# A change to a kernel

A Trainium2 kernel in Tile for eight cores. Each change is traced through the code before it is run; then its result is given, and at the end why.

## The inputs

From the reference program:

~~~python
kernel_name = 'mk_seq_preln_d1_jaxref_r8_23317b'
~~~

The reference program's inputs, by name, type and shape, before any split over the cores:

~~~text
L0_attn_hidden_states: bfloat16 [8, 256, 256]
L0_attn_Wq: bfloat16 [256, 256]
L0_attn_Wk: bfloat16 [256, 256]
L0_attn_Wv: bfloat16 [256, 256]
L0_attn_Wo: bfloat16 [256, 256]
L0_ffn_router_gate: bfloat16 [8, 256]
L0_ffn_expert_gate_up: bfloat16 [8, 256, 256]
L0_ffn_expert_down: bfloat16 [8, 128, 256]
~~~

## The kernel

This version passes the check below. Lines that stand in the diff are not repeated here, as marked.

~~~python
import numpy as np
import ml_dtypes
from concourse import mybir, bass
from concourse.libnrt import PhysicalAddress, get_dma_mask_from_physical, logical_to_physical_core_id
F32 = mybir.dt.float32
BF = mybir.dt.bfloat16
HF = mybir.dt.float16
I32 = mybir.dt.int32
A = mybir.AluOpType
AF = mybir.ActivationFunctionType
# ... lines 11 to 50 stand in the diff
    q = np.arange(256)
    out = np.zeros((128, 4 + 256), np.float32)
    out[:, 0] = 0.25 * (par == 0)
    out[:, 1] = 0.25 * (par == 1)
    out[:, 2] = -1.0 * (par == 0)
    out[:, 3] = -1.0 * (par == 1)
    out[:, 4:] = (1.0 / (q // 32 + 1 + 1e-6))[None, :]
    return out
def kernel(tc, ins, outs):
    nc = tc.nc
    V, S, T, G = nc.vector, nc.scalar, nc.tensor, nc.gpsimd
    ET = mybir.EngineType
    x_d = ins["L0_attn_hidden_states"]
    out = outs[0]
    cb_d = nc.inline_tensor(_consts(), name="cb_tab")
    cs_d = nc.inline_tensor(_safe_consts(), name="cs_tab")
    cf_d = nc.inline_tensor(_fconsts(), name="cf_tab")
    NCB = cb_d.shape[1]
    with (
        tc.sbuf_pool(name="sb", bufs=1) as sb,
        tc.psum_pool(name="ps", bufs=1) as ps,
        tc.manual_schedule(engines={ET.PE, ET.Activation, ET.DVE, ET.Pool}),
    ):
        def sct(shape=(128, 512), dt=F32, n="sc"):
            return ps.tile(list(shape), dt, name=n, tag="sc", bufs=8)
        def sbt(name, shape, dt=F32):
            return sb.tile([128] + list(shape), dt, name=name)
        S.preload_act_table_set("natural_log_exp_and_others")
        x = sbt("x", [2, 256], BF)
        cb = sbt("cb", [NCB], BF)
        cf = sbt("cf", [260])
        W = {n: sbt(n, [2, 256], BF) for n in ("Wq", "Wk", "Wv", "Wo")}
        def ldw(e, n):
            e.dma_start(out=W[n][:], in_=ins["L0_attn_" + n].rearrange("(c p) d -> p c d", p=128))
        nc.sync.dma_start(out=x[:], in_=x_d[0].rearrange("(t p) d -> p t d", p=128))
        nc.scalar.dma_start(out=cb[:, 0:256], in_=cb_d[:, 0:256])
        ldw(nc.sync, "Wk")
        ldw(nc.scalar, "Wq")
        ldw(nc.sync, "Wv")
        nc.sync.dma_start(out=cf[:], in_=cf_d[:, :])
        nc.sync.dma_start(out=cb[:, 256:], in_=cb_d[:, 256:])
        ldw(nc.sync, "Wo")
        wr = sb.tile([8, 256], BF, name="wr")
        nc.sync.dma_start(out=wr[:], in_=ins["L0_ffn_router_gate"][:, :])
        gu = sbt("gu", [8, 2, 256], BF)
        gud = ins["L0_ffn_expert_gate_up"].rearrange("e (c p) f -> p e c f", p=128)
        dn = sbt("dn", [8, 256], BF)
        for i in range(2):
# ... lines 99 to 110 stand in the diff
        V.memset(one[:], 1.0)
        def fill(n, tile):
            for _ in range(n):
                T.matmul(tile[:], z[:, 0:128], z[:], start=True, stop=True)
        pz = sct((128, 4, 128), n="x11")
        fill(7, pz)
        shift = sbt("shift", [1])
        G.memset(shift[:], SHIFT)
        mhalf = sbt("mhalf", [1])
# ... lines 120 to 127 stand in the diff
            p = wp[n] = sct((128, 2, 256), BF)
# ... lines 129 to 134 stand in the diff
            if split:
                o_ = WT[n][:].rearrange("p t c (g e) -> p (c g) t e", g=4)
                i_ = p[:].rearrange("p c (g t e) -> p (c g) t e", g=4, t=2)
# ... lines 138 to 160 stand in the diff
        kb = sbt("kb", [2, 2, 2, 128], HF)
        krm = sbt("krm", [2, 2, 8])
        kr = sbt("kr", [2, 8])
        v = [sbt(f"v{t}", [16, 16], HF) for t in range(2)]
        def norm1(t):
# ... lines 166 to 181 stand in the diff
                for c in range(2):
                    T.matmul(p[:, m, :], WT[n][:, m, c, :], src[:, c, :], start=c == 0, stop=c == 1)
            return p
        def values(t):
            p = sct((128, 256))
            for c in range(2):
                T.matmul(p[:], xTp[t][:, c, :], WT["Wv"][:, c].rearrange("p o e -> p (o e)"), start=c == 0, stop=c == 1)
# ... lines 189 to 196 stand in the diff
            )
        def kbound(t, eng):
            eng.tensor_copy(
                kb[:, t].rearrange("p r m (j k) -> p (r m j) k", j=4),
                krm[:, t].rearrange("p r m -> p (r m)")[:, :, None].broadcast_to([128, 16, 32]),
            )
        def qmask(t, r, pq):
# ... lines 204 to 216 stand in the diff
        def rows(g):
            return slice(32 * g, 32 * g + 32)
        def masked(qt, kt, g):
            return (qt, kt) == (0, 0) or (qt, kt) == (1, 1) and g > 1
        def mask_mm():
            p = sct((128, 4, 128))
            T.matmul(p[:], I, MASK[:, None, :].broadcast_to([128, 4, 128]), start=True, stop=False)
            return p
        def scores(qt, kt, gs):
            ss = {g: P.get(("s", qt, kt, g)) or (mask_mm() if masked(qt, kt, g) else sct((128, 4, 128))) for g in gs}
            for i in range(4):
                for g in gs:
                    T.matmul(ss[g][:, i, :], kT[rows(g), kt, i // 2, :], qm[rows(g), qt, i % 2, i // 2, :], start=not masked(qt, kt, g) and i == 0, stop=False)
            for i in range(4):
                for g in gs:
                    T.matmul(ss[g][:, i, :], kb[rows(g), kt, i % 2, i // 2, :], aq[rows(g), qt, i // 2, :], start=False, stop=i == 3)
            return ss
        def exps(qt, kt, g, s_):
            if masked(qt, kt, g):
                S.activation(E[4 * (qt + kt) + g][:], s_[:], AF.Exp)
            else:
                S.activation(E[4 * (qt + kt) + g][:], s_[:], AF.Exp, bias=shift[:])
# ... lines 239 to 274 stand in the diff
        ys = [sbt(f"y{t}", [256], BF) for t in range(2)]
        xT2 = [sbt(f"xT2{t}", [2, 128], HF) for t in range(2)]
        B = [sbt(f"B{t}", [8, 128], HF) for t in range(2)]
        h2 = [sbt(f"h2{t}", [8, 128], HF) for t in range(2)]
        rt = [(sbt(f"mxr{t}", [8]), sbt(f"nm{t}", [1]), sbt(f"th{t}", [8]), sbt(f"mk{t}", [8]), sbt(f"scr{t}", [8], HF)) for t in range(2)]
        ln2 = [bn(f"f{t}", [0]) for t in range(2)]
        hh = [[(sbt(f"sg{t}{q}", [4, 128], HF), sbt(f"h1{t}{q}", [4, 128], HF)) for q in range(2)] for t in range(2)]
# ... lines 282 to 289 stand in the diff
            st, mv, r = ln2[t]
            V.bn_aggr(mv[:, 0], st[:, 0])
        def add_eps(t):
            st, mv, r = ln2[t]
            V.tensor_scalar(r[:], mv[:, :, 1], 1e-5, None, A.add)
        def neg_mean(t):
            V.tensor_scalar(mh[t][:], ln2[t][1][:, 0, 0:1], -1.0, None, A.mult)
        def rstd(t):
            r = ln2[t][2]
            G.tensor_tensor(r[:], r[:], mhalf[:], A.pow)
        def diag(t):
            V.tensor_scalar(dg[t][:], I, ln2[t][2][:, 0:1], None, A.mult)
        def xpose2(t, p=None):
            p = sct((128, 2, 128))[:] if p is None else p
            for c in range(2):
                T.matmul(p[:, c, :], x1h[t][:, c * 128 : c * 128 + 128], dg[t][:], start=True, stop=False)
                T.matmul(p[:, c, :], mh[t][:, 0:1].broadcast_to([128, 128]), dg[t][:], start=False, stop=True)
            return p
        def logits(t, pl=None):
            pl = sct((128, 8))[:] if pl is None else pl
            for c in range(2):
                T.matmul(pl, xT2[t][:, c, :], WT["r"][:, c, :], start=c == 0, stop=c == 1)
            return pl
        def top2(t, pl):
            mx, nm, th, mk, sc = rt[t]
            V.max(mx[:], pl)
        def middle(t):
            mx, nm, th, mk, sc = rt[t]
            V.tensor_scalar(nm[:], mx[:, 0:1], mx[:, 1:2], -0.5, A.add, A.mult)
        def tanh(t, pl):
            mx, nm, th, mk, sc = rt[t]
            S.activation(th[:], pl, AF.Tanh, bias=nm[:])
        def keep(t, pl):
            mx, nm, th, mk, sc = rt[t]
            V.tensor_scalar(mk[:], pl, mx[:, 1:2], None, A.is_ge)
        def share(t):
            mx, nm, th, mk, sc = rt[t]
            V.scalar_tensor_tensor(sc[:], th[:], 1.0, mk[:], A.add, A.mult)
        def weights(t, q, pb=None):
            pb = sct((128, 4, 128)) if pb is None else pb
            for e in range(4):
                T.matmul(pb[:, e, :], rt[t][4][:, 4 * q + e : 4 * q + e + 1].broadcast_to([128, 128]), HALF, start=True, stop=True)
            return pb
        def wevac(t, q, pb):
            S.copy(B[t][:, 4 * q : 4 * q + 4], pb[:])
        def gate_up(t, q, s_, p=None):
            p = sct((128, 4, 128)) if p is None else p
            for i in range(4):
                for c in range(2):
                    T.matmul(p[:, i, :], gu[:, 4 * q + i, c, s_::2], xT2[t][:, c, :], start=c == 0, stop=c == 1)
            return p
        def silu(t, q, p):
            S.activation(hh[t][q][0][:], p[:], AF.Silu)
        def glu(t, q, p):
            sg, h1 = hh[t][q]
            V.tensor_tensor(h1[:], p[:], sg[:], A.mult)
        def prescale(t, q):
            sg = hh[t][q][0]
            G.tensor_tensor(sg[:], sg[:], B[t][:, 4 * q : 4 * q + 4], A.mult)
        def glu_scaled(t, q, p):
            V.tensor_tensor(h2[t][:, 4 * q : 4 * q + 4], p[:], hh[t][q][0][:], A.mult)
        def scale(t, q):
            V.tensor_tensor(h2[t][:, 4 * q : 4 * q + 4], hh[t][q][1][:], B[t][:, 4 * q : 4 * q + 4], A.mult)
# ... lines 353 to 376 stand in the diff
                G.tensor_copy(
                    qbd[rows(g), :, 2 * g : 2 * g + 2, :].rearrange("p t r q -> p r t q"), qm[rows(g), qt]
                )
            for kt in range(qt + 1):
                diag = kt == qt
                for g in range(4):
                    for r in range(2):
                        G.tensor_scalar(kbd[rows(g), :, 2 * g + r, :], kT[rows(g), kt], cf[rows(g), r : r + 1], None, A.mult)
                V.tensor_tensor(kv[:], qm[:, qt, 0], qm[:, qt, 1], A.add)
                V.tensor_scalar(kv[:], kv[:], 4.0, None, A.mult)
                for t in range(2):
                    for half in range(2):
                        T.matmul(p[:], kv[:, t, :], kbd[:, t, 4 * half : 4 * half + 4, :], start=True, stop=True)
                        mo = mx[:].rearrange("p (a t r) j -> p t a r j", t=2, r=2)[:, t, 2 * half : 2 * half + 2]
                        for a_ in range(2):
                            pa = p[:, 2 * a_ : 2 * a_ + 2, :]
                            if diag:
                                V.tensor_tensor(sm[:, 0:2], pa, MASKD[:, None, :].broadcast_to([128, 2, 128]), A.add)
                                pa = sm[:, 0:2]
                            V.tensor_reduce(mo[:, a_], pa.rearrange("p h (j k) -> p h j k", j=4), X, A.max)
                T.matmul(p[0:64, 0, :], mx[:].rearrange("p h j -> p (h j)"), I, start=True, stop=True)
                V.tensor_copy(mT[0:64], p[0:64, 0, :])
                V.tensor_tensor(
                    mbd[0:64], mT[0:64][:, None, :].broadcast_to([64, 16, 128]), delta[:, :, None].broadcast_to([64, 16, 128]), A.mult
                )
                for t in range(2):
                    for half in range(2):
                        T.matmul(p[:], kT[:, kt, t, :], qbd[:, t, 4 * half : 4 * half + 4, :], start=True, stop=False)
                        mb = mbd[0:64].rearrange("p (a t r) q -> p t a r q", t=2, r=2)[:, t, 2 * half : 2 * half + 2]
                        T.matmul(p[:], ind[0:64], mb, start=False, stop=True)
                        src = p[:]
                        if diag:
                            V.tensor_tensor(sm[:, 0:4], p[:], MASKT[:, None, :].broadcast_to([128, 4, 128]), A.add)
# ... lines 410 to 437 stand in the diff
        big = sbt("big", [128], BF)
# ... lines 439 to 445 stand in the diff
            T.matmul(pf[:], cnt[:, qt : qt + 1], one[:, 0:1], start=True, stop=True)
            V.tensor_copy(fi[qt][:], pf[:])
        def is_bad(qt):
            return nc.values_load(fi[qt][0:1, 0:1], min_val=0, max_val=128, skip_runtime_bounds_check_because="a count of at most 128 ones")
        cctx = tc.collective(replica_groups=[list(range(8))], shared_outs=[every[0][:], every[1][:]], sems=2)
        cc = cctx.__enter__()
        def to_rank0(arm, r):
            first = arm.logical - arm.logical % 8
            src, dst = (logical_to_physical_core_id(first + i, arm.node_id_4) for i in (r, 0))
            return PhysicalAddress.from_phys(dst, node_id=arm.node_id_4), get_dma_mask_from_physical(src, dst)
        def send(t):
            for arm in tc.SwitchCoreId([ET.Pool]):
                r = arm.logical % 8
                pa, mask = to_rank0(arm, r)
                cc.remote_dma(
                    every[t][:, r], ys[t][:], remote_sem=cc.sems[t], pid=pa.pnc, routing_id=pa.rid, dma_engine_mask=mask
                )
        def store(t):
            for arm in tc.SwitchCoreId([ET.Pool, ET.SP]):
                if arm.logical % 8 == 0:
                    cc.wait_inc(cc.sems[t], sum(to_rank0(arm, r)[1].bit_count() for r in range(8)), acquire=[every[t][:]])
                    nc.sync.dma_start(out=out[:, t * 128 : t * 128 + 128, :].rearrange("r p f -> p r f"), in_=every[t][:])
# ... lines 468 to 493 stand in the diff
            "IF0": branch0,
        }
        def group(key, f):
            for g, s_ in f.items():
                P["s", key // 10, key % 10, g] = s_
        ops["s10"] = lambda: group(10, scores(1, 0, (0, 1, 2, 3)))
        ops["s10a"] = lambda: group(10, scores(1, 0, (0, 1)))
        ops["s10b"] = lambda: group(10, scores(1, 0, (2, 3)))
        ops["s11a"] = lambda: group(11, scores(1, 1, (0, 1)))
        ops["s11b"] = lambda: group(11, scores(1, 1, (2, 3)))
        for qt, kt in ((0, 0), (1, 0), (1, 1)):
# ... lines 505 to 518 stand in the diff
            ops["na" + n] = lambda t=t: V.bn_aggr(ln1[1][:, t], ln1[0][:, t])
            ops["ln" + n] = lambda t=t: S.activation(ln1[2][:, t : t + 1], ln1[1][:, t, 1:2], AF.Ln, bias=eps[:])
# ... lines 521 to 545 stand in the diff
            ops["mh" + n] = lambda t=t: neg_mean(t)
# ... lines 547 to 560 stand in the diff
                m = f"{t}{q}"
                for kt in range(t + 1):
                    ops[f"mm{m}{kt}"] = lambda a=(t, q, kt): merge_part(*a)
                ops["gg" + m] = lambda a=(t, q): put(("g", *a), gate_up(*a, 0))
                ops["gu" + m] = lambda a=(t, q): put(("u", *a), gate_up(*a, 1))
                ops["sg" + m] = lambda a=(t, q): silu(*a, P[("g", *a)])
                ops["w" + m] = lambda a=(t, q): put(("w", *a), weights(*a))
                ops["b" + m] = lambda a=(t, q): wevac(*a, P[("w", *a)])
                ops["ps" + m] = lambda a=(t, q): prescale(*a)
                ops["gs" + m] = lambda a=(t, q): glu_scaled(*a, P[("u", *a)])
                ops["gl" + m] = lambda a=(t, q): glu(*a, P[("u", *a)])
# ... lines 572 to 593 stand in the diff
            top2(1, pl)
            middle(1)
            tanh(1, pl)
            keep(1, pl)
            share(1)
            for q in range(2):
                wevac(1, q, weights(1, q, tc_))
                silu(1, q, gate_up(1, q, 0, ta))
# ... lines 602 to 608 stand in the diff
~~~

## The check

Each version is built for the chip and then run in the instruction-level simulator with its race detector on. The run must end, and the outputs must be finite and agree with the reference within bounds. A version can fail by a data race, a semaphore race, a deadlock, NaN or inf, wrong values, a read of memory that it has not written, or a refusal by the build. The simulator fills memory that was never written with NaN and refuses most reads of bytes that still belong to an earlier tile. Tile gives a tile its slot at its first write; tiles of one tag take their slots in the order in which the code first writes them, while other ready work may be reordered; a deadlock over slots is found when the kernel is built.

## Change 1, to the kernel above

~~~diff
--- before.py
+++ after.py
@@ -11,40 +11,36 @@
 X = mybir.AxisListType.X
 SHIFT = 78.0
 TINY = 1e-37
-LIMIT = 1e33
+LIMIT = 1e30
 def input_shard_spec():
     return {"L0_attn_hidden_states": (("core_a", "core_b", "hbm"), None, None)}
 def _consts():
     p = np.arange(128)
     ident = np.eye(128, dtype=np.float32)
-    blk = (p[:, None] // 32) == (p[None, :] // 32)
-    cent = ident - blk.astype(np.float32) / 32.0
     mask = np.where(p[:, None] > p[None, :], -1e30, SHIFT).astype(np.float32)
     oh = np.zeros((128, 128), np.float32)
     oh[p // 32, p] = 1.0
-    up = np.zeros((128, 4, 4, 17), np.float32)
-    low = np.zeros((128, 4, 4, 17), np.float32)
+    up = np.zeros((128, 16, 4), np.float32)
+    low = np.zeros((128, 16, 4), np.float32)
     for i in range(4):
-        low[i, :, :, 16] = TINY
+        low[i] = TINY
         for j in range(4):
-            up[i, :, j, 16] = 1.0 if j > i else TINY
-    half = 0.5 * ident
-    cols = [ident, cent, mask, oh, up.reshape(128, 272), low.reshape(128, 272), half]
+            up[i, :, j] = 1.0 if j > i else TINY
+    kb = np.zeros((128, 4), np.float32)
+    kb[p, p // 32] = 1.0
+    cols = [ident, 0.5 * ident, mask, oh, up.reshape(128, 64), low.reshape(128, 64), kb]
     return np.concatenate(cols, axis=1).astype(ml_dtypes.bfloat16)
 def _safe_consts():
     p = np.arange(128)
     blk = (p[:, None] // 32) == (p[None, :] // 32)
     maskd = np.where(blk & (p[None, :] > p[:, None]), -1e30, 0.0)
     mask = np.where(p[:, None] > p[None, :], -1e30, 0.0)
-    up = np.zeros((128, 8, 4))
-    for j in range(4):
-        up[:, :, j] = (j > p // 32)[:, None]
     ind = np.zeros((128, 128))
     delta = np.zeros((128, 16))
     for r in range(64):
         ind[r, 32 * (r % 4) : 32 * (r % 4) + 32] = -1.0
         delta[r, r // 4] = 1.0
-    return np.concatenate([maskd, mask, up.reshape(128, 32), ind, delta], axis=1).astype(np.float32)
+    return np.concatenate([maskd, mask, ind, delta], axis=1).astype(np.float32)
 def _fconsts():
     p = np.arange(128)
     par = (p // 16) % 2
@@ -99,12 +95,12 @@
             nc.sync.dma_start(out=gu[:, 4 * i : 4 * i + 4], in_=gud[:, 4 * i : 4 * i + 4])
         nc.sync.dma_start(out=dn[:], in_=ins["L0_ffn_expert_down"].rearrange("e p f -> p e f"))
         I = cb[:, 0:128]
-        IC = cb[:, 0:256]
+        HALF = cb[:, 128:256]
         MASK = cb[:, 256:384]
         OH = cb[:, 384:512]
-        UP = cb[:, 512:784].rearrange("p (h c) -> p h c", h=4)
-        LOW = cb[:, 784:1056].rearrange("p (h c) -> p h c", h=4)
-        HALF = cb[:, 1056:1184]
+        UP = cb[:, 512:576]
+        LOW = cb[:, 576:640]
+        KB = cb[:, 640:644]
         z = sbt("z", [512], BF)
         V.memset(z[:], 0.0)
         one = sbt("one", [128], BF)
@@ -120,8 +116,9 @@
         G.memset(mhalf[:], -0.5)
         eps = sbt("eps", [1])
         G.memset(eps[:], 1e-5)
-        vbd = sbt("vbd", [2, 16, 4, 17], HF)
+        vbd = sbt("vbd", [2, 16, 4, 16], HF)
         G.memset(vbd[:, 0], 0.0)
+        G.memset(vbd[:, 1], 0.0)
         WT = {}
         wp = {}
         def weight_mm(n):
@@ -129,6 +126,8 @@
             for c in range(2):
                 for o in range(2):
                     T.transpose(p[:, c, o * 128 : o * 128 + 128], W[n][:, o, c * 128 : c * 128 + 128], I)
+        def copy(e, o_, i_):
+            S.copy(o_, i_) if e == "A" else V.tensor_copy(o_, i_)
         def weight_ev(n, split, eng):
             p = wp[n]
             WT[n] = sbt(n + "T", [2, 2, 128], BF)
@@ -138,23 +137,14 @@
             else:
                 o_ = WT[n][:].rearrange("p c o e -> p c (o e)")
                 i_ = p[:]
-            if eng is S:
-                S.copy(o_, i_)
-            else:
-                V.tensor_copy(o_, i_)
+            copy(eng, o_, i_)
         def bn(n, srcs):
             k = len(srcs)
             st, mv, r = sbt("st" + n, [k, 6]), sbt("mv" + n, [k, 2]), sbt("rs" + n, [k])
             return st, mv, r
         ln1 = bn("a", [0, 1])
-        for j in range(4):
-            G.memset(vbd[32 * j : 32 * j + 32, 0, :, j, 16:17], 1.0)
-        G.memset(vbd[:, 1], 0.0)
-        for j in range(4):
-            G.memset(vbd[32 * j : 32 * j + 32, 1, :, j, 16:17], 1.0)
         xn1 = [sbt(f"xna{t}", [256], HF) for t in range(2)]
         xTp = [sbt(f"xTp{t}", [2, 128], HF) for t in range(2)]
-        xTc = [sbt(f"xTc{t}", [2, 128], HF) for t in range(2)]
         qm = sbt("qm", [2, 2, 2, 128], HF)
         aq = sbt("aq", [2, 2, 128], HF)
         kT = sbt("kT", [2, 2, 128], HF)
@@ -166,16 +156,10 @@
             st, mv, r = ln1
             V.tensor_scalar(xn1[t][:], x[:, t, :], mv[:, t, 0:1], r[:, t : t + 1], A.subtract, A.mult)
         def xpose(t):
-            ps_ = [sct((128, 2, 128)) for _ in range(2)]
-            for s_ in range(2):
-                for c in range(2):
-                    T.matmul(
-                        ps_[s_][:, c, :], xn1[t][:, c * 128 : c * 128 + 128], cb[:, 128 - 128 * s_ : 256 - 128 * s_], start=True, stop=True
-                    )
-            return ps_
-        def xevac(t, ps_):
-            V.tensor_copy(xTc[t][:], ps_[0][:])
-            S.copy(xTp[t][:], ps_[1][:])
+            p = sct((128, 2, 128))
+            for c in range(2):
+                T.matmul(p[:, c, :], xn1[t][:, c * 128 : c * 128 + 128], I, start=True, stop=True)
+            return p
         def proj(n, src):
             p = sct((128, 2, 128))
             for m in range(2):
@@ -189,8 +173,8 @@
             return p
         def kmax(t, pk):
             V.tensor_reduce(kr[:, t], pk[:].rearrange("p m (j k) -> p (m j) k", j=4), X, A.max, apply_absolute_value=True)
-        def kcopy(t, pk):
-            V.tensor_copy(kT[:, t], pk[:])
+        def kcopy(e, t, pk):
+            copy(e, kT[:, t], pk[:])
         def kmask(t):
             V.tensor_tensor(
                 krm[:, t], kr[:, t][:, None, :].broadcast_to([128, 2, 8]), cf[:, 2:4, None].broadcast_to([128, 2, 8]), A.mult
@@ -204,13 +188,13 @@
             S.activation(qm[:, t, r], pq[:], AF.Copy, scale=cf[:, r : r + 1])
         def qabs(t, pq):
             S.activation(aq[:, t], pq[:], AF.Abs, scale=0.25)
-        def vcopy(t, pv):
-            V.tensor_copy(v[t][:], pv[:].rearrange("p (h d) -> p h d", d=16))
+        def vcopy(e, t, pv):
+            copy(e, v[t][:], pv[:].rearrange("p (h d) -> p h d", d=16))
         def vblocks(t):
             for j in range(4):
-                G.tensor_copy(vbd[32 * j : 32 * j + 32, t, :, j, 0:16], v[t][32 * j : 32 * j + 32])
+                G.tensor_copy(vbd[32 * j : 32 * j + 32, t, :, j, :], v[t][32 * j : 32 * j + 32])
         O = [sbt(f"O{t}", [2, 4, 256], HF) for t in range(2)]
-        R = sbt("R", [3, 2, 8, 4])
+        R = sbt("R", [3, 2, 32])
         merged = [sbt(f"m{t}", [2, 128], HF) for t in range(2)]
         E = [sbt(f"e{i}", [4, 128], BF) for i in range(12)]
         x1 = [None, None]
@@ -239,36 +223,34 @@
         def causal(g):
             e = E[8 + g]
             G.affine_select(out=e[:], in_=e[:], pattern=[[0, 4], [1, 128]], compare_op=A.is_ge, fill=0.0, base=0, channel_multiplier=-1)
-        def sums(qt, kt, g):
-            o = sct((128, 4, 128))
-            T.matmul(o[:, :, 0:68], OH, UP if kt == qt else LOW, start=True, stop=False)
+        def totals(qt, kt, s_):
+            T.matmul(s_[:], OH, UP if kt == qt else LOW, start=True, stop=True)
+        def sums(qt, kt, g, o, s_):
+            gp, b = g // 2, g % 2
             for i in range(4):
-                T.matmul(
-                    o[:, i, 0:68], E[4 * (qt + kt) + g][:, i, :],
-                    vbd[:, kt, 4 * g + i].rearrange("p j e -> p (j e)"), start=False, stop=i == 3,
-                )
-            return o
-        def blocks(o):
-            return o[:, :, 0:68].rearrange("p h (j e) -> p h j e", e=17)
-        def recip(qt, kt, g, o):
-            V.reciprocal(R[:, qt + kt, g // 2, 4 * (g % 2) : 4 * (g % 2) + 4], blocks(o)[:, :, :, 16])
-        def divide(qt, kt, g, o):
+                e, h = E[4 * (qt + kt) + g][:, i, :], 4 * b + i
+                T.matmul(o[:, h], e, vbd[:, kt, 8 * gp + h].rearrange("p j e -> p (j e)"), start=True, stop=True)
+                T.matmul(s_[:, gp, 4 * h : 4 * h + 4], e, KB, start=False, stop=True, skip_group_check=True)
+        def recip(qt, kt, gp, s_):
+            V.reciprocal(R[:, qt + kt, gp], s_[:, gp])
+        def divide(qt, kt, gp, o):
             V.tensor_tensor(
-                O[qt][:, kt].rearrange("p j (g h d) -> p g h j d", g=4, h=4)[:, g],
-                blocks(o)[:, :, :, 0:16],
-                R[:, qt + kt, g // 2, 4 * (g % 2) : 4 * (g % 2) + 4, :, None].broadcast_to([128, 4, 4, 16]), A.mult,
+                O[qt][:, kt].rearrange("p j (g h d) -> p g h j d", g=2, h=8)[:, gp],
+                o[:].rearrange("p h (j d) -> p h j d", j=4),
+                R[:, qt + kt, gp].rearrange("p (h j) -> p h j", j=4)[:, :, :, None].broadcast_to([128, 8, 4, 16]), A.mult,
             )
-        def merge_mm(qt, pm, gp, kt):
+        def merge_mm(qt, pm, gp, kt, first):
             for j in range(4):
                 T.matmul(
                     pm[:, gp, :], O[qt][:, kt, j, gp * 128 : gp * 128 + 128], I,
-                    start=(kt, j) == (0, 0), stop=(kt, j) == (qt, 3),
+                    start=first and j == 0, stop=True, skip_group_check=True,
                 )
         def merge(qt, pm):
             rn = cf[:, 4 + 128 * qt : 4 + 128 * qt + 128]
             V.tensor_tensor(merged[qt][:], pm, rn[:, None, :].broadcast_to([128, 2, 128]), A.mult)
+        def residual(qt):
+            T.matmul(x1[qt], I, x[:, qt, :], start=True, stop=False)
         def project(qt):
-            T.matmul(x1[qt], I, x[:, qt, :], start=True, stop=False)
             for gp in range(2):
                 T.matmul(x1[qt], merged[qt][:, gp, :], WT["Wo"][:, gp].rearrange("p o e -> p (o e)"), start=False, stop=gp == 1)
         every = [sbt(f"every{t}", [8, 256], BF) for t in range(2)]
@@ -282,8 +264,8 @@
         x1h = [sbt(f"x1h{t}", [256], HF) for t in range(2)]
         dg = [sbt(f"dg{t}", [128], HF) for t in range(2)]
         mh = [sbt(f"mh{t}", [1], HF) for t in range(2)]
-        def half(t):
-            S.copy(x1h[t][:], x1[t])
+        def half(e, t):
+            copy(e, x1h[t][:], x1[t])
         def stats(t):
             V.bn_stats(ln2[t][0][:, 0], x1[t])
         def aggr(t):
@@ -353,24 +335,22 @@
         def down(t, q):
             for e in range(4 * q, 4 * q + 4):
                 T.matmul(x1[t], h2[t][:, e, :], dn[:, e, :], start=False, stop=e == 7, skip_group_check=True)
-        cs = sbt("cs", [432])
+        cs = sbt("cs", [400])
         MASKD, MASKT = cs[:, 0:128], cs[:, 128:256]
-        UPT = cs[:, 256:288].rearrange("p (h j) -> p h j", j=4)
         ind = sbt("ind", [128], BF)
-        delta = cs[0:64, 416:432]
+        delta = cs[0:64, 384:400]
         sm = sbt("sm", [8, 128])
         mbd = sbt("mbd", [16, 128], BF)
         mx = sbt("mx", [16, 4], BF)
         mT = sbt("mT", [128], BF)
-        sS = sbt("sS", [8, 4])
         qbd = sbt("qbd", [2, 8, 128], HF)
         kbd = sbt("kbd", [2, 8, 128], HF)
         osum = sbt("osum", [256])
         on = sbt("on", [256], HF)
         kv = sbt("kv", [2, 128], HF)
-        def attention_true_max(qt, p, o):
+        def attention_true_max(qt, p, o, so):
             nc.sync.dma_start(out=cs[:], in_=cs_d[:, :])
-            V.tensor_copy(ind[:], cs[:, 288:416])
+            V.tensor_copy(ind[:], cs[:, 256:384])
             G.memset(qbd[:], 0.0)
             G.memset(kbd[:], 0.0)
             for g in range(4):
@@ -410,28 +390,19 @@
                             src = sm[:, 0:4]
                         for a_ in range(2):
                             S.activation(E[4 * (qt + kt) + 2 * half + a_][:, 2 * t : 2 * t + 2], src[:, 2 * a_ : 2 * a_ + 2], AF.Exp)
+                totals(qt, kt, so)
                 for gp in range(2):
                     for b in range(2):
-                        for i in range(4):
-                            T.matmul(
-                                o[b][:, i, 0:68], E[4 * (qt + kt) + 2 * gp + b][:, i, :],
-                                vbd[:, kt, 8 * gp + 4 * b + i].rearrange("p j e -> p (j e)"), start=True, stop=True,
-                            )
-                        so = blocks(o[b])[:, :, :, 16]
-                        sb_ = sS[:, 4 * b : 4 * b + 4]
-                        if diag:
-                            V.tensor_tensor(sb_, so, UPT[:, 0:4], A.add)
-                        else:
-                            V.tensor_copy(sb_, so)
-                        V.reciprocal(R[:, qt + kt, gp, 4 * b : 4 * b + 4], sb_)
-                    for b in range(2):
-                        divide(qt, kt, 2 * gp + b, o[b])
+                        sums(qt, kt, 2 * gp + b, o, so)
+                    recip(qt, kt, gp, so)
+                    divide(qt, kt, gp, o)
             V.tensor_reduce(osum[:], O[qt][:, 0 : qt + 1].rearrange("p k j f -> p f k j"), mybir.AxisListType.XY, A.add)
             V.tensor_copy(on[:], osum[:])
             pm = p[:, 0:2, :]
             for gp in range(2):
                 T.matmul(pm[:, gp, :], on[:, gp * 128 : gp * 128 + 128], I, start=True, stop=True)
             merge(qt, pm)
+            residual(qt)
             project(qt)
         fi = [sb.tile([1, 1], I32, name=f"fi{t}") for t in range(2)]
         cnt = sbt("cnt", [2], BF)
@@ -439,7 +410,7 @@
         def check(qt):
             n = 64 * (qt + 1)
             V.tensor_scalar(
-                big[:, 0:n], R[:, qt : 2 * qt + 1].rearrange("p a b c d -> p (a b c d)"), LIMIT, None, A.is_ge, A.max, accum_out=cnt[:, qt : qt + 1]
+                big[:, 0:n], R[:, qt : 2 * qt + 1].rearrange("p a b c -> p (a b c)"), LIMIT, None, A.is_ge, A.max, accum_out=cnt[:, qt : qt + 1]
             )
         def check2(qt):
             pf = sct((1, 1))
@@ -468,26 +439,34 @@
         P = {}
         def put(k, v_):
             P[k] = v_
-        def pr(t):
+        def rx(t):
             x1[t] = sct((128, 256), n="x10")[:] if t == 0 else pz[:, 0:2, :].rearrange("p a b -> p (a b)")
-            project(t)
+            residual(t)
         def wr_mm():
             p = P["wr"] = sct((128, 2, 8), BF)
             for c in range(2):
                 T.transpose(p[:, c, :], wr[:, c * 128 : c * 128 + 128], I[0:8, 0:8])
         WT["r"] = sbt("WrT", [2, 8], BF)
         def merge_part(t, gp, kt):
-            if (gp, kt) == (0, 0):
+            first = ("m", t) not in P
+            if first:
                 P["m", t] = sct((128, 2, 128))
-            merge_mm(t, P["m", t], gp, kt)
+            merge_mm(t, P["m", t], gp, kt, first)
+        def sums_of(qt, kt, g):
+            n = (qt, kt, g // 2)
+            if ("t", qt, kt) not in P:
+                P["t", qt, kt] = sct((128, 2, 32))
+                totals(qt, kt, P["t", qt, kt])
+            if ("o", *n) not in P:
+                P[("o", *n)] = sct((128, 8, 64))
+            sums(qt, kt, g, P[("o", *n)], P["t", qt, kt])
         def branch0():
             bad = is_bad(0)
             with tc.If(bad > 0, preferred_fallthrough_block=False):
-                fo = [sct((128, 4, 128)) for _ in range(2)]
-                attention_true_max(0, pz, fo)
+                attention_true_max(0, pz, sct((128, 8, 64)), pz[:, 0, 0:64].rearrange("p (a b) -> p a b", a=2))
         ops = {
             "wr_mm": wr_mm,
-            "wre": lambda: V.tensor_copy(WT["r"][:], P["wr"][:]),
+            "wre": lambda e: copy(e, WT["r"][:], P["wr"][:]),
             "pre": lambda: P.update({("s", 0, 0, g): mask_mm() for g in range(4)}),
             "s00": lambda: scores(0, 0, (0, 1, 2, 3)),
             "tl": lambda: S.preload_act_table_set("silu_and_others"),
@@ -505,14 +484,16 @@
             for g in range(4):
                 n = f"{qt}{kt}{g}"
                 ops["e" + n] = lambda a=(qt, kt, g): exps(*a, P[("s", *a)])
-                ops["su" + n] = lambda a=(qt, kt, g): put(("o", *a), sums(*a))
-                ops["rc" + n] = lambda a=(qt, kt, g): recip(*a, P[("o", *a)])
-                ops["dv" + n] = lambda a=(qt, kt, g): divide(*a, P[("o", *a)])
+                ops["su" + n] = lambda a=(qt, kt, g): sums_of(*a)
+            for gp in range(2):
+                n = f"{qt}{kt}{gp}"
+                ops["rc" + n] = lambda a=(qt, kt, gp): recip(*a, P["t", a[0], a[1]])
+                ops["dv" + n] = lambda a=(qt, kt, gp): divide(*a, P[("o", *a)])
         for g in range(4):
             ops[f"af{g}"] = lambda g=g: causal(g)
-        for w, e in ("kD", "qA", "vA", "oD"):
+        for w in "kqvo":
             ops[f"W{w}m"] = lambda w=w: weight_mm("W" + w)
-            ops[f"W{w}e"] = lambda w=w, e=e: weight_ev("W" + w, w in "kq", S if e == "A" else V)
+            ops[f"W{w}e"] = lambda e, w=w: weight_ev("W" + w, w in "kq", e)
         for t in range(2):
             n = str(t)
             ops["nb" + n] = lambda t=t: V.bn_stats(ln1[0][:, t], x[:, t, :])
@@ -521,25 +502,25 @@
             ops["le" + n] = lambda t=t: S.activation(ln1[2][:, t : t + 1], ln1[2][:, t : t + 1], AF.Exp, scale=-0.5)
             ops["xn" + n] = lambda t=t: norm1(t)
             ops["xp" + n] = lambda t=t: put(("x", t), xpose(t))
-            ops["xTc" + n] = lambda t=t: V.tensor_copy(xTc[t][:], P["x", t][0][:])
-            ops["xTp" + n] = lambda t=t: S.copy(xTp[t][:], P["x", t][1][:])
+            ops["xTp" + n] = lambda e, t=t: copy(e, xTp[t][:], P["x", t][:])
             ops["pq" + n] = lambda t=t: put(("q", t), proj("Wq", xTp[t]))
-            ops["pk" + n] = lambda t=t: put(("k", t), proj("Wk", xTc[t]))
+            ops["pk" + n] = lambda t=t: put(("k", t), proj("Wk", xTp[t]))
             ops["pv" + n] = lambda t=t: put(("v", t), values(t))
             ops["qa" + n] = lambda t=t: qmask(t, 0, P["q", t])
             ops["qb" + n] = lambda t=t: qmask(t, 1, P["q", t])
             ops["qc" + n] = lambda t=t: qabs(t, P["q", t])
             ops["kr" + n] = lambda t=t: kmax(t, P["k", t])
-            ops["kt" + n] = lambda t=t: kcopy(t, P["k", t])
+            ops["kt" + n] = lambda e, t=t: kcopy(e, t, P["k", t])
             ops["km" + n] = lambda t=t: kmask(t)
             ops["kb" + n] = lambda t=t: kbound(t, V)
-            ops["v" + n] = lambda t=t: vcopy(t, P["v", t])
+            ops["v" + n] = lambda e, t=t: vcopy(e, t, P["v", t])
             ops["vb" + n] = lambda t=t: vblocks(t)
             ops["ck" + n] = lambda t=t: check(t)
             ops["cm" + n] = lambda t=t: check2(t)
             ops["mg" + n] = lambda t=t: merge(t, P["m", t][:])
-            ops["pr" + n] = lambda t=t: pr(t)
-            ops["xh" + n] = lambda t=t: half(t)
+            ops["rx" + n] = lambda t=t: rx(t)
+            ops["pr" + n] = lambda t=t: project(t)
+            ops["xh" + n] = lambda e, t=t: half(e, t)
             ops["bn" + n] = lambda t=t: stats(t)
             ops["ag" + n] = lambda t=t: aggr(t)
             ops["ep" + n] = lambda t=t: add_eps(t)
@@ -547,14 +528,14 @@
             ops["pw" + n] = lambda t=t: rstd(t)
             ops["dg" + n] = lambda t=t: diag(t)
             ops["xp2" + n] = lambda t=t: put(("x2", t), xpose2(t))
-            ops["xe" + n] = lambda t=t: S.copy(xT2[t][:], P["x2", t])
+            ops["xe" + n] = lambda e, t=t: copy(e, xT2[t][:], P["x2", t])
             ops["rl" + n] = lambda t=t: put(("l", t), logits(t))
             ops["mx" + n] = lambda t=t: top2(t, P["l", t])
             ops["nm" + n] = lambda t=t: middle(t)
             ops["th" + n] = lambda t=t: tanh(t, P["l", t])
             ops["mk" + n] = lambda t=t: keep(t, P["l", t])
             ops["sh" + n] = lambda t=t: share(t)
-            ops["y" + n] = lambda t=t: S.copy(ys[t][:], x1[t])
+            ops["y" + n] = lambda e, t=t: copy(e, ys[t][:], x1[t])
             ops["send" + n] = lambda t=t: send(t)
             ops["store" + n] = lambda t=t: store(t)
             for q in range(2):
@@ -572,22 +553,24 @@
                 ops["sl" + m] = lambda a=(t, q): scale(*a)
                 ops["dn" + m] = lambda a=(t, q): down(*a)
         order = (
-            "nb0 Wkm na0 ln0 Wqm le0 nb1 Wvm na1 ln1 le1 xn0 xp0 Wqe Wke Wve xn1 xp1 xTc0 pk0 xTp0 pq0 xTp1 xTc1 kr0 km0 kt0 "
-            "pv0 pre qc0 v0 qa0 kb0 vb0 pq1 pk1 qb0 qa1 kr1 qc1 s00 e000 km1 kt1 wr_mm wre e001 su000 kb1 e003 rc000 e002 pv1 "
-            "v1 su001 vb1 dv000 Wom Woe su003 rc003 su002 qb1 s10b s10a rc002 dv003 dv002 s11a e103 e101 rc001 ck0 dv001 "
-            "su103 rc103 e111 cm0 su101 rc101 dv101 af1 mm000 mm010 e102 su102 mg0 su111 dv103 e110 rc111 pr0 rc102 e100 "
-            "dv111 af0 IF0 xh0 dv102 su110 bn0 s11b ag0 e112 rc110 ep0 dv110 mh0 su100 rc100 e113 pw0 su112 dg0 tl xp20 su113 "
-            "dv100 rc112 dv112 rc113 dv113 mm100 xe0 mm101 ck1 mm110 mm111 mg1 gg01 pr1 rl0 gu00 sg01 mx0 nm0 xh1 bn1 ag1 cm1 "
-            "gg00 ep1 gu01 th0 mk0 sg00 sh0 mh1 w00 pw1 dg1 b00 xp21 ps00 xe1 w01 rl1 mx1 gg10 b01 gg11 ps01 nm1 th1 mk1 sh1 "
-            "gs00 gu10 sg10 w11 w10 sg11 b11 gs01 dn00 gl10 dn01 b10 y0 send0 gu11 sl10 dn10 gl11 sl11 dn11 y1 store0"
+            "nb0 na0 ln0 le0 Wkm nb1 na1 xn0 Wke:D ln1 le1 Wqm Wqe:A xn1 xp0 xTp0:D Wvm xp1 xTp1:A pq0 qb0 pk0 Wve:D "
+            "pq1 kr0 qc0 qa0 pre km0 qc1 qb1 kt0:D pv0 pk1 qa1 kb0 v0:A kr1 kt1:A s00 km1 e001 wr_mm wre:D kb1 pv1 Wom "
+            "vb0 v1:D Woe:D e002 e003 s11a su002 su001 vb1 su003 e000 rc001 su000 s10b e111 rc000 af1 dv001 s10a e110 "
+            "su111 af0 e103 su110 dv000 su103 e102 mm000 e100 ck0 mm010 rc110 dv110 mg0 su102 su100 e101 su101 rc101 "
+            "rc100 cm0 dv101 s11b e113 dv100 rx0 e112 pr0 IF0 su113 tl su112 rx1 bn0 ag0 rc111 ep0 pw0 dv111 mm100 "
+            "mm110 mh0 mm101 mm111 dg0 ck1 mg1 xh0:A xp20 cm1 pr1 xe0:A rl0 mx0 gg01 gu00 bn1 nm0 th0 ag1 ep1 mh1 mk0 "
+            "gg00 sg01 sh0 w01 xh1:A pw1 b01 dg1 w00 sg00 xp21 ps01 gu01 b00 xe1:D rl1 mx1 nm1 gg10 gs01 th1 ps00 gu10 "
+            "sg10 mk1 gl10 gg11 sg11 gu11 sh1 gs00 gl11 w10 b10 w11 b11 sl10 dn00 dn01 y0:A send0 sl11 dn10 dn11 y1:A"
         )
         for n in order.split():
-            ops[n]()
+            n, _, e = n.partition(":")
+            ops[n](e) if e else ops[n]()
         bad = is_bad(1)
         with tc.If(bad > 0, preferred_fallthrough_block=False):
             ta, tb, tc_ = [sct((128, 4, 128)) for _ in range(3)]
-            attention_true_max(1, ta, (tb, tc_))
-            for f in (half, stats, aggr, add_eps, neg_mean, rstd, diag):
+            attention_true_max(1, ta, tb[:].rearrange("p a (b c) -> p (a b) c", c=64), ta[:, 0, 0:64].rearrange("p (a b) -> p a b", a=2))
+            half("A", 1)
+            for f in (stats, aggr, add_eps, neg_mean, rstd, diag):
                 f(1)
             S.copy(xT2[1][:], xpose2(1, ta[:, 0:2, :]))
             pl = logits(1, tb[:, 0, 0:8])
@@ -602,7 +585,7 @@
                 glu(1, q, gate_up(1, q, 1, tb))
                 scale(1, q)
                 down(1, q)
-        S.copy(ys[1][:], x1[1])
+            S.copy(ys[1][:], x1[1])
         send(1)
         store(1)
         cctx.__exit__(None, None, None)
~~~

### Trace

1. The hunks in order.
 - Constants: `LIMIT` 1e33 to 1e30; `cent` goes; `up`/`low` become 64 columns each; `KB` is new; `cs` shrinks to 400 columns.
 - Views of `cb`: `HALF` and `LOW` move, `UP` shrinks, `KB` is new.
 - `vbd` loses its ones column; `copy(e, ...)` is added; `xTc` goes.
 - `xpose` makes one PSUM tile; the evacuations take an engine letter.
 - `R` becomes `[3, 2, 32]`; `sums` is split into `totals` and `sums` with two tiles of tag "sc"; `recip`/`divide` go per half `gp`.
 - `merge_mm` takes `first`; `residual` leaves `project`.
 - `attention_true_max` takes `o` and `so`; `sS` and `UPT` go.
 - `branch0` and the final If pass, as `so`, a view of the tile that they pass as `p`.
 - The `ops` table and the `order` string are rewritten; the last `S.copy(ys[1][:], x1[1])` moves into the If.

2. Do the constant offsets agree? ident 0:128, half 128:256, mask 256:384, oh 384:512, up 512:576, low 576:640, kb 640:644, which gives `NCB` = 644. The views match. The first load takes `cb[:, 0:256]` and the second `cb[:, 256:]`, so all columns are written. `cs` holds 128 + 128 + 128 + 16 = 400: `ind` reads 256:384 and `delta` 384:400. This closes.

3. Does dropping the centring of K break the softmax? Subtracting a block mean from K shifts all scores of one query in one block equally, and each block has its own denominator. Where the bound is looser, it can only make a sum smaller. `check` then sees R at or above `LIMIT` and the true-maximum branch runs. TINY 1e-37 keeps the reciprocal finite. This closes.

4. The denominators. `T.matmul(s_[:], OH, UP ..., start=True, stop=True)` writes all 64 fp32 columns of a tile of its own. `sums` then adds with `start=False` at `s_[:, gp, 4 * h : 4 * h + 4]`. With g=0, i=0: h=0, columns 0:4 of gp 0. With g=1, i=3: h=7, columns 28:32. With g=3, i=3: gp=1, h=7, columns 28:32. The Trainium skill's PSUM page says that a matmul without `first_mm` adds where the bit is set; `totals` set it on every column used. `o[:, h]` is 64 columns and uses `start=True` for each head; each start clears the bits of o's bank, but nothing accumulates there, and the data stay. The sums tile is a different bank. Shapes: `vbd[:, kt, 8 * gp + h]` is 4 x 16 = 64 columns, equal to `o[:, h]`. A two-dimensional moving operand of 64 elements meets an output of 2 x 32, as `fill` pairs 512 with 4 x 128. This closes.

5. `merge_mm`: `first = ("m", t) not in P` is read before the tile is put. For t=0, `mm000` starts with j=0 and clears the bank; `mm010` has no start and overwrites clear columns 128:256 at j=0, then adds. For t=1, `mm100 mm110 mm101 mm111` do the same, with kt=1 adding. `mg1` follows all four. This closes.

6. Slots of tag "sc", eight in all, with `pz` held throughout. Counting live tiles in code order:
 - After `pre`: pz, k0, q1 and four masks, 7. `kt0` frees k0; `pv0` and `pk1` bring 8; `qa1` frees q1.
 - After `s11a`, `su002`, `su001`: pz, s000, s110, s111, t00 and two o tiles, 7. `e000` frees one; `s10b` brings 8. `e111`, `rc000`, `dv001` free three.
 - `s10a` brings 7; `e110` frees one; `su111` adds two, 8.
 - `e103` and `dv000` free two; `su103` adds two, 8; `e102` frees one; `mm000` brings 8.
 - `e100`, `rc110`/`dv110`, `mg0` free three; later counts are lower, at most 6 in the FFN.
 No allocation exceeds eight even in written order, so no cycle over slots appears.

7. Producers before readers. `su111` follows `e111 af1` and `vb1`; `su110` follows `af0`; `rc101` follows `su103 su102`; `rc100` follows `su100 su101`; `ck0` follows `rc001 rc000`; `ck1` follows `rc111`. `tl` follows `IF0` and the last `e112`. `rx1` rewrites `pz` only after `IF0`, which uses `pz` as scratch. Each op that takes an engine has a letter: `Wke:D`, `Wqe:A`, `Wve:D`, `Woe:D`, `xTp0:D`, `xTp1:A`, `kt0:D`, `kt1:A`, `v0:A`, `v1:D`, `wre:D`, `xh0:A`, `xh1:A`, `xe0:A`, `xe1:D`, `y0:A`, `y1:A`. This closes.

8. The branches. In `branch0`, `p` and `so` share `pz`. `totals(qt, kt, so)` comes after the reads of `p[:]` for that kt, and `pm` is written after `recip` has read `so`; dependencies through the one tile order these. `project` is preceded by `residual`, with `start=True`. In the final branch, `ys[1]` is copied inside the If, and `y1:A` covers the other path. This closes.

9. Are all ops of the old list still called? The old string ends with `dn11 y1 store0`. The new one ends with `y0:A send0 sl11 dn10 dn11 y1:A`. Could `store0` stand earlier? Going through the nine new lines, no token `store0` occurs. Its definition remains, `ops["store" + n] = lambda t=t: store(t)`, but only the loop over `order.split()` calls it.

10. Could another line write that half? `out` is written only by `nc.sync.dma_start(out=out[:, t * 128 : t * 128 + 128, :]...)` in `store(t)`. The tail has `send(1)`, `store(1)` and `cctx.__exit__(None, None, None)`; the last hunk covers lines 602 to 608, so the tail is fully printed. `store(1)` writes rows 128:256 only. The exit's internals are not printed, but `shared_outs` names the SBUF tiles `every[0]` and `every[1]`, not `out`.

11. Consequence: `send0` delivers `ys[0]` into `every[0]` on rank 0 and increments `cc.sems[0]`, on which nothing printed waits any more. Rows 0:128 of `out` on rank 0 are never written, on every schedule. No instruction reads them, so no refused read arises inside the kernel; the comparison meets the fill. Never-written memory is filled with NaN, so half the output should be NaN. Whether the builder objects earlier to an unwaited collective semaphore cannot be told from the printed lines.

12. Weighing: the arithmetic, slot counts and producers all hold. The single certain fault is the missing `store0`. The forecast is NaN in the first 128 rows of the output; wrong values, should the output start from finite contents, or a refusal over the unwaited semaphore are the lesser possibilities.

Verdict before the run: it produces NaN or inf (chance of passing: 4 in 100).

### Result

The version failed with a semaphore race.

~~~text
concourse.bass_interp.WorkerRaceCondition: Worker process crashed during simulation: 1 (exit code 1)
Worker 1 raised bass_rust.SemaphoreRace: Pool (I-6617) clears semaphore 101:collective_0_88 from 96 to 0 but is not ordered after these increments of it, which may then land after it:
core 7 (I-904) (incremented it to 8)
core 3 (I-910) (incremented it to 24)
core 5 (I-906) (incremented it to 32)
core 6 (I-903) (incremented it to 40)
core 1 (I-908) (incremented it to 56)
core 4 (I-905) (incremented it to 64)
core 2 (I-909) (incremented it to 80)
core 0 (I-907) (incremented it to 96)
~~~

## Trying a fix

Steps 9 to 11 found it: the new `order` lacks `store0`. So `cc.wait_inc(cc.sems[0], ...)` is never announced, and Pool (I-6617) clears semaphore 101 from 96 to 0 with all eight cores' increments (I-903 to I-910) unordered. The token must return after `send0`.

~~~diff
--- before.py
+++ after.py
@@ -561,5 +561,5 @@
             "mm110 mh0 mm101 mm111 dg0 ck1 mg1 xh0:A xp20 cm1 pr1 xe0:A rl0 mx0 gg01 gu00 bn1 nm0 th0 ag1 ep1 mh1 mk0 "
             "gg00 sg01 sh0 w01 xh1:A pw1 b01 dg1 w00 sg00 xp21 ps01 gu01 b00 xe1:D rl1 mx1 nm1 gg10 gs01 th1 ps00 gu10 "
-            "sg10 mk1 gl10 gg11 sg11 gu11 sh1 gs00 gl11 w10 b10 w11 b11 sl10 dn00 dn01 y0:A send0 sl11 dn10 dn11 y1:A"
+            "sg10 mk1 gl10 gg11 sg11 gu11 sh1 gs00 gl11 w10 b10 w11 b11 sl10 dn00 dn01 y0:A send0 sl11 dn10 dn11 y1:A store0"
         )
         for n in order.split():
~~~

With `store0` after `y1:A`, its place in the passing kernel, rank 0 announces the count and stores rows 0:128, so the clear of semaphore 101 follows the increments. No tile of tag "sc" is added, and the wait holds readers and writers of `every[0]`. What remains is a second fault that the race hid, such as wrong values from the rewritten sums or a slip in the reordered list; the trace found none. Chance of passing: 88 in 100.

The patched version passed the check.

The run confirms that the missing `store0` was the only fault the check met; the patched version was not run on a chip. The patch cures the fault: it announces the count and restores the DMA of rows 0:128. It gives up no part of the change. "The token must return" is too strong: a call `store(0)` beside `store(1)` in the tail would announce the same count, so that place would serve too.

## Why change 1 failed

The rule is that, on a collective's slots, the end of a kernel waits only for announced counts (a tool fact). A slot that is sent to but has no announced count, and on which nothing else waits, is therefore cleared with nothing ordering the clear after its increments. Before the change, `store0` at the end of `order` announced it.

A chip would be harmed: no other printed instruction writes `out[:, 0:128, :]`, so half the result would be missing, and an increment landing after the clear would leave the slot nonzero (not run).

The trace in hindsight. Steps 9 and 10 found the lost `store0`, and step 11 said that nothing waits on `cc.sems[0]`. The fault was thus reached, but step 11 followed only the unwritten rows and set the semaphore aside with "Whether the builder objects earlier to an unwaited collective semaphore cannot be told".

Step 10 stopped at `cctx.__exit__(None, None, None)` as unprinted and did not ask how a slot handed out by `sems=2` is cleared. The printed lines pair each `remote_sem=cc.sems[t]` with one `cc.wait_inc(cc.sems[t], ...)`, and here slot 0 kept only the sender. The race is met while the simulator runs, before any output is compared, so step 12's ranking of NaN first was wrong.

The slot counts in step 6 and the accumulation argument in step 4 concern lines that the patched version leaves unchanged, and it passed. Step 9 miscounts: the new `order` string has eight lines, not nine, though its finding that none of them holds `store0` is right.

To carry over. When a list of scheduled ops is rewritten, compare old and new names, and for every `remote_dma` still sent check that the `wait_inc` on its semaphore slot is still called. A lost one whose store is lost with it, as here, shows first as an unordered clear of that slot, before the missing output is compared.
